# Rescheduling the embedding phase, residual centring, feature-column copies and the last streamed adjacency unit of a two-layer GNN kernel

A Trainium2 kernel in raw Bass, reviewed for correctness before it was run.

## The reference

~~~python
import numpy as np
import jax
import jax.numpy as jnp
def _softmax(x, axis=-1):
    return jax.nn.softmax(x, axis=axis)
def _gelu(x):
    return jax.nn.gelu(x, approximate=True)
def _silu(x):
    return jax.nn.silu(x)
def _sigmoid(x):
    return jax.nn.sigmoid(x)
def _layernorm(x, axis=-1, eps=1e-05):
    m = jnp.mean(x, axis=axis, keepdims=True)
    v = jnp.var(x, axis=axis, keepdims=True)
    return (x - m) / jnp.sqrt(v + eps)
def _scatter_add(tgt, idx, src, axis=0):
    return tgt.at[idx].add(src)
def _segment_sum(src, seg, n):
    return jax.ops.segment_sum(src, seg, n)
kernel_name = 'mk_adj_preln_d2_adj_r2_b9e55c'
def setup_inputs(seed: int=0):
    np.random.seed(seed)
    _w = jnp.asarray
    def _rec_inputs():
        import jax
        import jax.numpy as jnp
        _gk = jax.random.key(seed)
        x = 0.0001732 + 1 * jax.random.normal(jax.random.fold_in(_gk, 1), (5120, 64), jnp.float32)
        _w = (1.0 + jnp.arange(5120, dtype=jnp.float32)) ** (-0.5)
        _w = _w / _w.mean()
        _pij = jnp.clip(0.00078125 * _w[:, None] * _w[None, :], 0.0, 1.0)
        _a = jax.random.uniform(jax.random.fold_in(_gk, 2), (5120, 5120)) < _pij
        _af = _a.astype(jnp.float32)
        _af = _af * jax.random.uniform(jax.random.fold_in(_gk, 3), (5120, 5120), jnp.float32, 0.05, 0.02)
        adj = _af
        return (x, adj)
    x, adj = _rec_inputs()
    def _L0_gnn_setup():
        import jax, jax.numpy as jnp
        import numpy as np
        N_USERS = 2048
        N_ITEMS = 3072
        EMB = 64
        LN_EPS = 1e-05
        key = jax.random.key(seed)
        ks = jax.random.split(key, 10)
        N = N_USERS + N_ITEMS
        ego = jax.random.normal(ks[0], (N, EMB), jnp.float32)
        adj = (jax.random.uniform(ks[1], (N, N), jnp.float32) < 0.01).astype(jnp.float32) * 0.02
        xav = float(np.sqrt(6.0 / (EMB + EMB)))
        W_u = jax.random.uniform(ks[2], (EMB, EMB), jnp.float32, -xav, xav)
        W_i = jax.random.uniform(ks[3], (EMB, EMB), jnp.float32, -xav, xav)
        diag_u = jax.random.uniform(ks[4], (N_USERS,), jnp.float32, 0.99, 1.01)
        diag_i = jax.random.uniform(ks[5], (N_ITEMS,), jnp.float32, 0.99, 1.01)
        par_u = jax.random.uniform(ks[6], (2,), jnp.float32, 0.0, 0.99)
        par_i = jax.random.uniform(ks[7], (2,), jnp.float32, 0.0, 0.99)
        ln_gamma = jnp.ones((EMB,), jnp.float32)
        ln_beta = jnp.zeros((EMB,), jnp.float32)
        return {'ego_embeddings': ego, 'adj': adj, 'W_u': W_u, 'diag_u': diag_u, 'par_u': par_u, 'W_i': W_i, 'diag_i': diag_i, 'par_i': par_i, 'ln_gamma': ln_gamma, 'ln_beta': ln_beta}
    _L0_gnn_all = _L0_gnn_setup()
    _L0_gnn_in = {k: v for k, v in _L0_gnn_all.items() if k in ('W_u', 'diag_u', 'par_u', 'W_i', 'diag_i', 'par_i', 'ln_gamma', 'ln_beta')}
    del _L0_gnn_all
    def _L1_gnn_setup():
        import jax, jax.numpy as jnp
        import numpy as np
        N = 8192
        F_IN = 64
        F_OUT = 64
        key = jax.random.key(seed)
        k1, k2, k3 = jax.random.split(key, 3)
        features = jax.random.normal(k1, (N, F_IN), dtype=jnp.float32)
        adj = jax.random.uniform(k2, (N, N), dtype=jnp.float32)
        W = jax.random.normal(k3, (F_OUT, 2 * F_IN), dtype=jnp.float32)
        return {'features': features, 'adj': adj, 'W': W}
    _L1_gnn_all = _L1_gnn_setup()
    _L1_gnn_in = {k: v for k, v in _L1_gnn_all.items() if k in ('W',)}
    del _L1_gnn_all
    return {'x': x, 'adj': adj, 'L0_gnn_W_u': _L0_gnn_in['W_u'], 'L0_gnn_diag_u': _L0_gnn_in['diag_u'], 'L0_gnn_par_u': _L0_gnn_in['par_u'], 'L0_gnn_W_i': _L0_gnn_in['W_i'], 'L0_gnn_diag_i': _L0_gnn_in['diag_i'], 'L0_gnn_par_i': _L0_gnn_in['par_i'], 'L0_gnn_ln_gamma': _L0_gnn_in['ln_gamma'], 'L0_gnn_ln_beta': _L0_gnn_in['ln_beta'], 'L1_gnn_W': _L1_gnn_in['W']}
def reference(x, adj, L0_gnn_W_u, L0_gnn_diag_u, L0_gnn_par_u, L0_gnn_W_i, L0_gnn_diag_i, L0_gnn_par_i, L0_gnn_ln_gamma, L0_gnn_ln_beta, L1_gnn_W):
    import jax
    import jax.numpy as jnp
    def _L0_gnn_ref(ego_embeddings, adj, W_u, diag_u, par_u, W_i, diag_i, par_i, ln_gamma, ln_beta):
        import jax, jax.numpy as jnp
        import numpy as np
        N_USERS = 2048
        N_ITEMS = 3072
        EMB = 64
        LN_EPS = 1e-05
        nu = diag_u.shape[0]
        res = ego_embeddings
        ego_u = ego_embeddings[:nu]
        ego_i = ego_embeddings[nu:]
        u = par_u[0] * par_u[1] * (diag_u[:, None] * ego_u @ W_u) + ego_u
        i = par_i[0] * par_i[1] * (diag_i[:, None] * ego_i @ W_i) + ego_i
        e = jnp.concatenate([u, i], axis=0)
        h = adj @ (adj.T @ e)
        mu = jnp.mean(h, axis=-1, keepdims=True)
        var = jnp.var(h, axis=-1, keepdims=True)
        out = (h - mu) * jax.lax.rsqrt(var + LN_EPS) * ln_gamma + ln_beta + res
        return out
    def _L1_gnn_ref(features, adj, W):
        import jax, jax.numpy as jnp
        import numpy as np
        N = 8192
        F_IN = 64
        F_OUT = 64
        neigh = jnp.matmul(adj, features)
        deg = jnp.sum(adj, axis=1, keepdims=True) + 1.0
        neigh = neigh / deg
        data = jnp.concatenate([features, neigh], axis=-1)
        return jnp.matmul(data, W.T)
    h = jnp.maximum(_layernorm(x, axis=-1), 0.0)
    x = x + _L0_gnn_ref(h, adj, L0_gnn_W_u, L0_gnn_diag_u, L0_gnn_par_u, L0_gnn_W_i, L0_gnn_diag_i, L0_gnn_par_i, L0_gnn_ln_gamma, L0_gnn_ln_beta)
    h = jnp.maximum(_layernorm(x, axis=-1), 0.0)
    x = x + _L1_gnn_ref(h, adj, L1_gnn_W)
    return x
_drawn_inputs = setup_inputs
def setup_inputs(seed=0):
    import zlib
    import numpy as np
    out = dict(_drawn_inputs(seed))
    spreads = {'L0_gnn_ln_gamma': (1.0, 0.2), 'L0_gnn_ln_beta': (0.0, 0.1)}
    factors = {'L0_gnn_diag_u': 8.0, 'L0_gnn_W_i': 3.483, 'L0_gnn_diag_i': 8.0}
    for name, (base, spread) in spreads.items():
        noise = np.random.default_rng([zlib.crc32(name.encode()), seed]).standard_normal(out[name].shape)
        drawn = base * np.exp(spread * noise) if base else spread * noise
        out[name] = jnp.asarray(drawn.astype(out[name].dtype))
    for name, factor in factors.items():
        out[name] = (out[name] * factor).astype(out[name].dtype)
    return out
~~~

## The kernel before

This version passed the check below.

Parts that the change does not touch are left out, as marked.

~~~python
from contextlib import ExitStack
import concourse.bass as bass
from concourse import mybir
F32 = mybir.dt.float32
ALU = mybir.AluOpType
ACT = mybir.ActivationFunctionType
AX = mybir.AxisListType.X
P = 128
HALF = 64
BLK = 32
EPS = 1e-5
def gnn_kernel(nc, x, adj, w_u, diag_u, par_u, w_i, diag_i, par_i, gamma, beta, w_l1, out):
    N, E = x.shape
    N_USERS = diag_u.shape[0]
    assert E == HALF and w_l1.shape[0] == E
    TILES = N // P
    Q = 4
    GW = Q * P
    GROUPS = N // GW
    CW = 512
    CC = CW // P
    SW = CW // 4
    SUPER = N // (2 * CW)
    TURNS = GROUPS * CC + 1
    BANKS = GROUPS // 2
    CHUNKS = TILES // 8
    CT = 8
    QUARTER = N // 4
    UW = 256
    UNITS = QUARTER // UW
    UC = UW // BLK
    POOL_CHUNKS = [0, 2, 3]
    C1_ORDER = [1, 0, 2, 4, 3]
    assert CC == Q and UNITS * 2 == GROUPS and CW == 2 * UW and N_USERS % (CT * P) == 0
    with ExitStack() as ctx:
        def sb(name, shape):
            return ctx.enter_context(nc.sbuf_tensor(name, shape, F32))
        def bank(name):
            return ctx.enter_context(nc.psum_tensor(name, [P, 512], F32))
        def sem(name):
            return ctx.enter_context(nc.semaphore(name))
# ... lines 42 to 57 left out
        FIRST = [0, 1, 2, 0, 1, 2, 0, 1, 2, 1]
# ... lines 59 to 97 left out
        after = 0
        def place(n):
            nonlocal after
            after += n
# ... lines 102 to 109 left out
        H = [bank(f"H{b}") for b in range(BANKS)]
        TT = bank("TT")
        TA = [bank("TA0"), bank("TA1")]
        mid = [TA[0], TA[1], TT, H[0], H[1]]
        midg = [H[2], H[3], H[4], TA[0], TA[1]]
        x_full = [sem(f"x_full{c}") for c in range(CHUNKS)]
        const_full = sem("const_full")
        wi_full = sem("wi_full")
        late_full = sem("late_full")
        turned_full = [sem(f"turned_full{R}") for R in range(GROUPS)]
        first_full = [sem(f"first_full{k}") for k in range(3)]
        striped_full = [sem(f"striped_full{k}") for k in range(2)]
        strip_full = [sem(f"strip_full{k}") for k in range(2)]
        last_full = sem("last_full")
        unit_full = [sem(f"unit_full{s}") for s in range(UNITS)]
        ident_step = sem("ident_step")
        zeros_ready = sem("zeros_ready")
        zeros_used = sem("zeros_used")
        consts_ready = sem("consts_ready")
        dve_chain = sem("dve_chain")
        pool_chain = sem("pool_chain")
        const_t = sem("const_t")
        late_t = sem("late_t")
        gam_ready = sem("gam_ready")
        late_ready = sem("late_ready")
        res_mid = sem("res_mid")
        mean_psum = sem("mean_psum")
        gc_psum = sem("gc_psum")
# ... lines 138 to 188 left out
        out_v = out.rearrange("(c p) e -> p c e", p=P)
        def both(ap, n):
            return ap.unsqueeze(2).to_broadcast([P, n, E])
        def rows(ap, n):
            return ap.unsqueeze(1).to_broadcast([P, n, E])
        def tiles(k):
            return slice(CT * k, CT * k + CT)
        def strips(eng, g, dst, col, quarter, blocks):
            w = dst.shape[2]
            cols = slice(col + g * quarter, col + g * quarter + w) if isinstance(col, int) \
                else bass.ds(col + g * quarter, w)
            return eng.dma_start(dst[BLK * g:BLK * g + BLK, :, :], a_strip[:, blocks, cols])
        def group_blocks(R):
            n = GW // BLK
            return slice(n * R, n * R + n) if isinstance(R, int) else bass.ds(R * n, n)
        def unit_place(m):
            return unit_t[:, m, :, :] if m < 2 else third_t if m == 2 else unit_t[:, (m - 1) % 2, :, :]
        def turned_place(R, last):
            return last_turned if last and R == GROUPS - 1 else turned_t[:, R % 2]
        def strip_place(R, last):
            return last_strips[R - GROUPS + 2] if last and R >= GROUPS - 2 else strip_t[:, R % 2]
        def turn(R, c):
            return R * CC + c + (1 if R else 0)
        block = ctx.enter_context(nc.Block())
        @block.sync
        def _(sp):
            for k in range(CHUNKS):
                sp.dma_start(xs[:, tiles(k), :], x_v[:, tiles(k), :]).then_inc(x_full[k], 16)
            def load_turned(R, col):
                sp.dma_start(turned[:, R, :, :], a_panel[R][:, :, col]).then_inc(turned_full[R], 16)
# ... lines 219 to 221 left out
            for R in range(GROUPS):
# ... lines 223 to 229 left out
                elif FIRST[R] == 2:
                    sp.wait_ge(h0_ready, CHUNKS)
                sp.dma_start(first_place[FIRST[R]], a_panel[R][:, :, CW:2 * CW]).then_inc(first_full[FIRST[R]], 16)
                if R == 6:
                    sp.wait_ge(h0_ready, CHUNKS)
                    for g in range(2):
                        strips(sp, g, strip_in[:, 0, :, :], CW, SW, group_blocks(0)).then_inc(strip_full[0], 16)
            with sp.Fori(0, SUPER - 1) as i:
                for R in range(GROUPS):
# ... lines 239 to 259 left out
            for R in range(GROUPS):
                if R < GROUPS - 1:
                    sp.wait_ge(strip_t_full, (SUPER - 1) * GROUPS + R)
                    for g in range(2):
                        strips(sp, g, strip_in[:, (R + 1) % 2, :, :], (2 * SUPER - 1) * CW, SW,
                               group_blocks(R + 1)).then_inc(strip_full[(R + 1) % 2], 16)
                if R == 0:
                    for g in range(2):
                        strips(sp, g, last_in, 0, QUARTER, group_blocks(GROUPS - 1))\
                            .then_inc(last_full, 16)
                if R % 2:
                    m = R // 2
                    sp.wait_ge(blocks_t, (SUPER - 1) * TILES + Q * (R + 1))
                    for g in range(2):
                        strips(sp, g, unit_in[:, m, :, :], m * UW, QUARTER, group_blocks(0))\
                            .then_inc(unit_full[m], 16)
            def load_units(R, units=range(UNITS)):
                for v in units:
                    sp.wait_ge(unit_t_full, R * (2 * UNITS) + (2 * (v + 1) - 2 * UNITS))
                    for g in range(2):
                        strips(sp, g, unit_in[:, v, :, :], v * UW, QUARTER, group_blocks(R))\
                            .then_inc(unit_full[v], 16)
            sp.wait_ge(unit_t_full, 3)
            with sp.Fori(1, GROUPS - 1) as R:
                load_units(R)
            load_units(GROUPS - 1, range(1, UNITS))
            for s in range(2):
                sp.wait_ge(stored[s], 16 * (GROUPS // 2))
        @block.gpsimd
        def _(pool):
            pool.memset(ident[:, :], 0.0).then_inc(ident_step, 1)
            pool.memset(zero_w[:, :], 0.0).then_inc(zeros_ready, 1)
            pool.memset(hT[:, 0, :], 0.0).then_inc(zeros_ready, 1)
            pool.memset(center[:, :], 0.0).then_inc(ident_step, 1)
            pool.wait_ge(ident_step, 2)
# ... lines 295 to 297 left out
            for k in range(CHUNKS):
# ... lines 299 to 302 left out
                pool.tensor_tensor(res[:, tiles(k), :], res[:, tiles(k), :], rows(bet[:, :], CT), ALU.add)\
                    .then_inc(res_ready, 1)
            for b in POOL_CHUNKS:
                pool.wait_ge(cr_ready, 2 * b + 2)
# ... lines 307 to 311 left out
            for b in range(BANKS):
                pool.tensor_tensor(xs[:, tiles(b), :], cen[:, tiles(b), :], both(x1_mean[:, tiles(b)], CT), ALU.add)\
                    .then_inc(x1_ready, 1)
            pool.wait_ge(x1_ready, CHUNKS)
            pool.wait_ge(f_ready, CHUNKS)
            for u in range(2):
                pool.tensor_copy(stage[:, u, :, :], f_sb[:, Q * u:Q * u + Q, :]).then_inc(stage_ready, 1)
            def store(R, u):
                pool.wait_ge(obuf_ready, R + 1)
# ... lines 321 to 331 left out
        def _(pe):
            pe.wait_ge(ident_step, 3)
            pe.wait_ge(zeros_ready, 2)
            for R in range(GROUPS):
                a = HALF * (R % 2)
                mm = pe.matmul(H[R // 2][a:a + HALF, :], zero_w[:, :], hT[:, 0, :], start=True, stop=False,
                               skip_group_check=True)
            mm.then_inc(zeros_used, 1)
            pe.wait_ge(const_full, 16 * 6)
            pe.transpose(TA[0][:, 0:TILES], diag[:, :], ident[0:TILES, 0:TILES]).then_inc(const_t, 1)
            pe.wait_ge(consts_ready, 1)
            def embed(k):
                pe.wait_ge(h0_ready, k + 1)
                if k:
                    pe.wait_ge(h0T_ready, k)
                for j in range(Q):
                    pair = h0[:, CT * k + 2 * j:CT * k + 2 * j + 2, :].rearrange("p t e -> p (t e)")
                    mm = pe.transpose(TA[0][:, j * P:(j + 1) * P], pair, ident[:, :])
                mm.then_inc(h0T_psum, 1)
                pe.wait_ge(h0T_ready, k + 1)
                if k:
                    pe.wait_ge(e_ready, k)
                w = w_user if CT * k * P < N_USERS else w_item
                if w is w_item:
                    pe.wait_ge(wi_full, 16 * 2)
                for j in range(Q):
                    mm = pe.matmul(TA[1][:, j * P:(j + 1) * P], h0T[:, j, :], w[:, :], start=True, stop=True)
                mm.then_inc(hw_psum, 1)
            def share_turned(R, q):
                return pe.matmul(TT[0:HALF, :], e_sb[:, Q * R + q, :], turned[:, R, q, :],
                                 start=(R == 0 and q == 0), stop=(R == GROUPS - 1 and q == Q - 1),
                                 skip_group_check=True)
            def share_striped(R, q, place=None):
                place = striped[:, R % 2] if place is None else place
                return pe.matmul(TT[HALF:P, :], e_sb[:, Q * R + q, :], place[:, q, :],
                                 start=(R == 0 and q == 0), stop=(R == GROUPS - 1 and q == Q - 1),
                                 skip_group_check=True)
            def wait_loads(i1, R):
                pe.wait_ge(turned_full[R], i1 * 16)
                pe.wait_ge(striped_full[R % 2], (i1 - 2) * (16 * UNITS) + (16 * (R // 2) + 16))
            def share(i1, R):
                wait_loads(i1, R)
# ... lines 374 to 398 left out
            def add_strip(R, c, last):
# ... lines 400 to 402 left out
                if c == CC - 1:
                    mm.then_inc(sum_ready if last and R == GROUPS - 1 else strip_used, 1)
            def superpanel(i, last=False):
                for R in range(GROUPS):
# ... lines 407 to 435 left out
                if last:
                    for c in range(CC):
                        add_strip(GROUPS - 1, c, last)
                else:
                    wait_loads(i + 2, GROUPS - 1)
                    for c in range(CC):
                        add_strip(GROUPS - 1, c, last)
                        share_turned(GROUPS - 1, c)
                    turn_blocks(i + 1, 0, 0)
                    turn_blocks(i + 1, 0, 1)
                    for q in range(Q):
                        mm = share_striped(GROUPS - 1, q)
                    mm.then_inc(shared, Q)
            embed(0)
            for k in range(CHUNKS):
                if k + 1 < CHUNKS:
                    embed(k + 1)
                pe.wait_ge(e_ready, k + 1)
                if k == CHUNKS - 1:
                    pe.wait_ge(late_full, 16 * 7)
                    pe.transpose(TA[0][:, 0:64], wl[:, :], ident[0:E, 0:E])
                    pe.transpose(TA[0][:, 64:128], wl_sw[:, :], ident[0:E, 0:E])
                    pe.wait_ge(gam_ready, 1)
                    pe.matmul(TA[1][:, 0:P + 2], center[:, :], gam_center[:, :], start=True, stop=True).then_inc(late_t, 1)
                share_first(2 * k)
                share_first(2 * k + 1)
            pe.wait_ge(late_ready, 1)
            turn_blocks(0, 0, 0)
            turn_blocks(0, 0, 1)
            with pe.Fori(0, SUPER - 1) as i:
                superpanel(i)
            superpanel(SUPER - 1, last=True)
            for b in range(BANKS):
                pe.wait_ge(hT_ready, b + 1)
                if b == 3:
# ... lines 471 to 504 left out
                for j in range(2):
                    pe.matmul(TA[1][:, j * P:(j + 1) * P], fT[:, u, j, :], w1T[:, :], start=True, stop=True)
                for q in range(Q):
                    mm = pe.matmul(TA[1][:, (Q + q) * E:(Q + q + 1) * E], nT[:, u, q * P:(q + 1) * P],
                                   w2T[:, :], start=True, stop=True)
                mm.then_inc(out_psum, 1)
            def group_b(R, u, first=False):
                for v in range(UNITS):
                    m = R * UNITS + v
                    place = UNITS * u + v + (0 if isinstance(R, int) and R < 2 else 2 * UNITS)
                    if v == 0 and not first:
                        pe.wait_ge(nT_ready, R - 1)
                    for c in range(UC):
                        if c % (UC // 2) == 0:
                            pe.wait_ge(unit_t_full, m * 2 + (1 + c // (UC // 2)))
                        a = HALF * (c % 2)
                        mm = pe.matmul(H[u][a:a + HALF, :], f_cols[:, UC * v + c, :],
                                       unit_place(place)[:, c, :], start=(v == 0 and c < 2),
                                       stop=(v == UNITS - 1 and c >= UC - 2), skip_group_check=True)
                    mm.then_inc(unit_used, 1)
                    if v == 1:
                        group_out_t(R + 1, u)
                    if v == 3 and not (isinstance(R, int) and R == 0):
                        group_out(R, 1 - u)
            pe.wait_ge(unit_t_full, 3)
            pe.wait_ge(fcols_dve, 1)
            pe.wait_ge(fcols_act, 1)
            group_b(0, 0, first=True)
            group_b(1, 1, first=True)
# ... lines 534 to 538 left out
        def _(act):
# ... lines 540 to 546 left out
            for k in range(CHUNKS):
                act.wait_ge(cen_ready, k + 1)
                act.activation(sq[:, tiles(k), :], cen[:, tiles(k), :], ACT.Square).then_inc(sq_ready, 1)
            act.wait_ge(var_ready, 1)
            act.activation(s2[:, :], s1[:, :], ACT.Sqrt).then_inc(std_ready, 1)
            gamma_col = gamma.rearrange("(e o) -> e o", o=1)
            for dst, src in [(gam[0:E, :], gamma_col), (gam[E:P, :], gamma_col), (bet[:, :], beta.partition_broadcast(P)),
                             (wl[:, 0:E], w_l1[:, 0:E]), (wl[:, E:], w_l1[:, E:]),
                             (wl_sw[:, 0:E], w_l1[:, E:]), (wl_sw[:, E:], w_l1[:, 0:E])]:
                act.dma_start(dst, src).then_inc(late_full, 16)
            def degrees(i2, R, q0, n, first=False):
                for q in range(q0, q0 + n):
                    if not first or R:
                        act.wait_ge(deg_striped, Q * R + q - (Q - 1) if first else i2 * (TILES // 2) + (Q * R + q - (Q - 1)))
                    place = degp[:, i2 + 1, Q * R + q:Q * R + q + 1] if isinstance(i2, int) else \
                        degp[:, bass.ds(i2 + 1, 1), Q * R + q:Q * R + q + 1].rearrange("p a b -> p (a b)")
# ... lines 563 to 565 left out
            def to_sbuf(i, R, c, last=False):
                k = turn(R, c)
                act.wait_ge(blocks_t, i * TILES + (CC * R + c + 1))
                if c == 0 and last and R == GROUPS - 1:
                    act.wait_ge(res_ready, CHUNKS)
                elif c == 0 and R >= 2:
                    act.wait_ge(turned_used, i * GROUPS + (R - 1))
                act.copy(turned_place(R, last)[:, c, :], TA[k % 2][:, :]).then_inc(turn_full, 1)
            def superpanel(i, last=False):
                act.wait_ge(deg_striped, i * TILES + TILES)
                for R in range(GROUPS):
# ... lines 577 to 579 left out
                    if R and not last:
                        act.wait_ge(striped_full[(R - 1) % 2], i * (16 * UNITS) + (16 * ((R - 1) // 2) + 16))
                        degrees(i * 2 + 2, R - 1, 0, 2)
                    to_sbuf(i, R, 2, last)
# ... lines 584 to 590 left out
                    if not (last and R == GROUPS - 1):
                        if R:
                            act.wait_ge(strip_t_full, i * GROUPS + R)
                        for g in range(2, 4):
                            strips(act, g, strip_in[:, (R + 1) % 2, :, :],
                                   i * (2 * CW) + (CW if R < GROUPS - 1 else 3 * CW), SW,
                                   group_blocks((R + 1) % GROUPS)).then_inc(strip_full[(R + 1) % 2], 16)
                    if last and R == 0:
                        act.wait_ge(shared, SUPER * TILES)
# ... lines 600 to 609 left out
                if not last:
                    act.wait_ge(striped_full[(GROUPS - 1) % 2], i * (16 * UNITS) + 16 * UNITS)
                    degrees(i * 2 + 2, GROUPS - 1, 0, Q)
                    to_sbuf(i + 1, 0, 0)
                    to_sbuf(i + 1, 0, 1)
            act.wait_ge(zeros_used, 1)
            for k in range(CHUNKS + 1):
                if k < CHUNKS:
                    act.wait_ge(h0T_psum, k + 1)
                    if k:
                        act.wait_ge(hw_psum, k)
                    act.copy(h0T[:, :, :], TA[0][:, :].rearrange("p (j r) -> p j r", j=Q)).then_inc(h0T_ready, 1)
                for R in range(2 * k - 2, 2 * k):
                    if R >= 0:
                        act.wait_ge(first_full[FIRST[R]], 16 * (FIRST[:R].count(FIRST[R]) + 1))
                        degrees(0, R, 0, Q, first=True)
            for g in range(2, 4):
                strips(act, g, strip_in[:, 0, :, :], CW, SW, group_blocks(0)).then_inc(strip_full[0], 16)
            to_sbuf(0, 0, 0)
            to_sbuf(0, 0, 1)
# ... lines 630 to 633 left out
            for b in range(BANKS):
                act.copy(hT[:, b, :], H[b][:, :]).then_inc(hT_ready, 1)
            for b in range(BANKS):
                act.wait_ge(hc_psum, b + 1)
# ... lines 638 to 642 left out
            for v in range(2):
                act.wait_ge(unit_t_full, 3 + v)
                for g in range(2, 4):
                    strips(act, g, unit_in[:, v, :, :], v * UW, QUARTER, group_blocks(1)).then_inc(unit_full[v], 16)
            for b in C1_ORDER:
                if b in POOL_CHUNKS:
                    act.wait_ge(c1_pool, POOL_CHUNKS.index(b) + 1)
                else:
                    act.wait_ge(c1_ready, 1 + sum(a not in POOL_CHUNKS for a in range(b)))
                act.activation(sq[:, tiles(b), :], cen[:, tiles(b), :], ACT.Square).then_inc(c1sq_ready, 1)
            act.wait_ge(c1var_ready, 1)
            act.activation(s2[:, :], s1[:, :], ACT.Sqrt).then_inc(c1std_ready, 1)
            for g in range(2):
                act.wait_ge(f_ready, g + 2)
                for q in range(4):
                    cp = act.copy(f_cols[BLK * g:BLK * g + BLK, :, :].rearrange("p (a q) e -> p a q e", q=4)[:, :, q, :],
                                  f_sb[BLK * q:BLK * q + BLK, 10 * g:10 * g + 10, :])
            cp.then_inc(fcols_act, 1)
            def group_b(R, u, loads=range(UNITS), first=False):
                for v in range(UNITS):
                    if v in loads:
                        act.wait_ge(unit_t_full, R * (2 * UNITS) + 2 * (v + 1))
                        for g in range(2, 4):
                            strips(act, g, unit_in[:, v, :, :], v * UW, QUARTER, group_blocks(R + 1))\
                                .then_inc(unit_full[v], 16)
                    if v == 2:
                        act.wait_ge(fT_psum, R + 1)
                        if not first:
                            act.wait_ge(out_psum, R - 1)
                        act.copy(fT[:, u, :, :], TA[0][:, 0:2 * P].rearrange("p (j r) -> p j r", j=2))\
                            .then_inc(fT_ready, 1)
                act.wait_ge(unit_used, R * UNITS + UNITS)
                act.copy(nT[:, u, :], H[u][:, :]).then_inc(nT_ready, 1)
            group_b(0, 0, loads=range(2, UNITS), first=True)
            group_b(1, 1, first=True)
# ... lines 678 to 683 left out
        def _(dve):
            chain = [0]
            def link(ins):
                chain[0] += 1
                ins.then_inc(dve_chain, 1)
                dve.wait_ge(dve_chain, chain[0])
            def inverse(t):
                link(dve.reciprocal(rs[:, t], s2[:, t]))
# ... lines 692 to 701 left out
            link(dve.tensor_tensor(center[:, :], center[:, :], ident[:, :], ALU.add))
            def degrees(i2, i1, R):
                dve.wait_ge(turned_full[R], i1 * 16)
                place = degp[:, i2, Q * R:Q * R + Q] if isinstance(i2, int) else \
                    degp[:, bass.ds(i2, 1), Q * R:Q * R + Q].rearrange("p j q -> p (j q)")
                dve.tensor_reduce(place, turned[:, R, :, :], AX, ALU.add).then_inc(deg_turned, Q)
            for k in range(CHUNKS):
                dve.wait_ge(x_full[k], 16)
                dve.tensor_reduce(s1[:, tiles(k)], xs[:, tiles(k), :], AX, ALU.add).then_inc(dve_chain, 1)
            chain[0] += CHUNKS
            dve.wait_ge(dve_chain, chain[0])
            link(dve.tensor_scalar(s1[:, :], s1[:, :], 1.0 / E, None, ALU.mult))
            for k in range(CHUNKS):
                dve.tensor_tensor(cen[:, tiles(k), :], xs[:, tiles(k), :], both(s1[:, tiles(k)], CT), ALU.subtract)\
                    .then_inc(cen_ready, 1)
            dve.wait_ge(cen_ready, CHUNKS)
            for k in range(CHUNKS):
                dve.wait_ge(sq_ready, k + 1)
                dve.tensor_reduce(s1[:, tiles(k)], sq[:, tiles(k), :], AX, ALU.add).then_inc(dve_chain, 1)
            chain[0] += CHUNKS
            dve.wait_ge(dve_chain, chain[0])
            dve.tensor_scalar(s1[:, :], s1[:, :], 1.0 / E, EPS, ALU.mult, ALU.add).then_inc(var_ready, 1)
            dve.wait_ge(std_ready, 1)
            inverse(slice(0, TILES))
            for k in range(CHUNKS):
                dve.scalar_tensor_tensor(h0[:, tiles(k), :], cen[:, tiles(k), :], 0.0, both(rs[:, tiles(k)], CT),
                                         ALU.max, ALU.mult).then_inc(h0_ready, 1)
                if k == 0:
                    dve.wait_ge(const_t, 1)
                    dve.wait_ge(const_full, 16 * 6)
                    link(dve.tensor_tensor(parp[:, :], par[:, 0:4:2], par[:, 1:4:2], ALU.mult))
                    NU = N_USERS // P
# ... lines 734 to 737 left out
            for k in range(CHUNKS):
# ... lines 739 to 744 left out
                dve.tensor_tensor(e_sb[:, tiles(k), :], e_sb[:, tiles(k), :], h0[:, tiles(k), :], ALU.add)\
                    .then_inc(e_ready, 1)
            def transpose_half(src, k, half):
                c = slice(half * (UC // 2), (half + 1) * (UC // 2))
                cols = slice(half * (UW // 2), (half + 1) * (UW // 2))
                dve.transpose(unit_place(k)[:, c, :].rearrange("p c (b k) -> p b c k", k=BLK),
                              src[:, :, cols].rearrange("p b (c k) -> p b c k", k=BLK)).then_inc(unit_t_full, 1)
            def transpose_unit(src, k):
                for half in range(2):
                    transpose_half(src, k, half)
            def superpanel(i, last=False):
# ... lines 756 to 759 left out
                for R in range(GROUPS):
                    dve.wait_ge(strip_full[R % 2], i * (64 * UNITS) + (64 * (R // 2) + 64))
                    if R >= 2 and not (last and R >= GROUPS - 2):
                        dve.wait_ge(strip_used, i * GROUPS + (R - 1))
                    dve.transpose(strip_place(R, last).rearrange("p c (b k) -> p b c k", k=BLK),
                                  strip_in[:, R % 2, :, :].rearrange("p b (c k) -> p b c k", k=BLK))\
                        .then_inc(strip_t_full, 1)
                    if R and not last:
                        degrees(i * 2 + 2, i + 2, R - 1)
                    if last and R == 1:
                        dve.wait_ge(deg_turned, SUPER * TILES)
                        dve.wait_ge(deg_striped, SUPER * TILES)
                        link(dve.tensor_reduce(rdeg[:, :], degp[:, :, :].rearrange("p j c -> p c j"), AX, ALU.add))
                        link(dve.tensor_scalar(rdeg[:, :], rdeg[:, :], 1.0, None, ALU.add))
                        link(dve.reciprocal(rdeg[:, :], rdeg[:, :]))
                    if last and R == GROUPS - 2:
                        dve.wait_ge(unit_full[0], 64)
                        dve.wait_ge(turned_used, SUPER * GROUPS - 2)
                        transpose_half(unit_in[:, 0, :, :], 0, 1)
                        dve.wait_ge(unit_full[1], 64)
                        dve.wait_ge(strip_used, SUPER * GROUPS - 3)
                        transpose_half(unit_in[:, 1, :, :], 1, 0)
                if not last:
                    degrees(i * 2 + 2, i + 2, GROUPS - 1)
            dve.wait_ge(late_full, 16 * 7)
            link(dve.memset(gam_center[:, P:P + 2], 0.0))
            link(dve.tensor_scalar(gam_center[:, 0:P], center[:, :], gam[:, 0:1], None, ALU.mult))
            link(dve.tensor_scalar(gam_center[0:E, P:P + 1], gam[0:E, :], 1.0 / E, None, ALU.mult))
            dve.tensor_scalar(gam_center[E:P, P + 1:P + 2], gam[E:P, :], 1.0 / E, None, ALU.mult).then_inc(gam_ready, 1)
            for k in range(CHUNKS):
                dve.wait_ge(res_ready, k + 1)
                dve.tensor_reduce(res_mean[:, tiles(k)], res[:, tiles(k), :], AX, ALU.add).then_inc(dve_chain, 1)
            chain[0] += CHUNKS
            dve.wait_ge(dve_chain, chain[0])
            link(dve.tensor_scalar(res_mean[:, :], res_mean[:, :], 1.0 / E, None, ALU.mult))
            for k in range(CHUNKS):
                dve.tensor_tensor(res[:, tiles(k), :], res[:, tiles(k), :], both(res_mean[:, tiles(k)], CT),
                                  ALU.subtract).then_inc(res_mid, 1)
            dve.wait_ge(late_t, 1)
            link(dve.tensor_copy(w1T[0:E, 0:E], TA[0][0:E, 0:64]))
            link(dve.tensor_copy(w1T[E:P, E:P], TA[0][E:P, 64:128]))
            link(dve.tensor_copy(w2T[0:E, :], TA[0][0:E, 64:128]))
            link(dve.tensor_copy(w2T[E:P, :], TA[0][E:P, 0:64]))
            dve.tensor_copy(turn_center[:, :], TA[1][:, 0:P + 2]).then_inc(late_ready, 1)
            for R in range(2 * CHUNKS - 4, GROUPS):
                degrees(0, 1, R)
            with dve.Fori(0, SUPER - 1) as i:
                superpanel(i)
            superpanel(SUPER - 1, last=True)
            dve.wait_ge(turned_used, SUPER * GROUPS - 1)
            transpose_half(unit_in[:, 0, :, :], 0, 0)
            dve.wait_ge(strip_used, SUPER * GROUPS - 2)
            transpose_half(unit_in[:, 1, :, :], 1, 1)
            for b in range(BANKS):
                dve.wait_ge(hsq_ready, b + 1)
                dve.tensor_reduce(s1[:, tiles(b)], sq[:, tiles(b), :], AX, ALU.add).then_inc(dve_chain, 1)
            chain[0] += BANKS
            dve.wait_ge(dve_chain, chain[0])
            dve.tensor_scalar(s1[:, :], s1[:, :], 1.0 / E, EPS, ALU.mult, ALU.add).then_inc(hvar_ready, 1)
            dve.wait_ge(hstd_ready, 1)
            inverse(slice(0, TILES))
            dve.wait_ge(res_mid, CHUNKS)
            for b in range(BANKS):
                dve.wait_ge(gc_psum, b + 1)
                for h in range(2):
                    th = slice(CT * b + Q * h, CT * b + Q * h + Q)
                    dve.tensor_tensor(cen[:, th, :], midg[b][:, :].rearrange("p (q h e) -> p h q e", q=Q, h=2)[:, h],
                                      both(rs[:, th], Q), ALU.mult).then_inc(cr_ready, 1)
                if b not in POOL_CHUNKS:
                    dve.wait_ge(cr_ready, 2 * b + 2)
# ... lines 830 to 832 left out
            for n, b in enumerate(C1_ORDER):
                dve.wait_ge(c1sq_ready, n + 1)
                dve.tensor_reduce(s1[:, tiles(b)], sq[:, tiles(b), :], AX, ALU.add).then_inc(dve_chain, 1)
            chain[0] += BANKS
            dve.wait_ge(dve_chain, chain[0])
            dve.tensor_scalar(s1[:, :], s1[:, :], 1.0 / E, EPS, ALU.mult, ALU.add).then_inc(c1var_ready, 1)
            dve.wait_ge(mean_psum, 1)
            link(dve.tensor_tensor(x1_mean[:, :].rearrange("p (b h q) -> p b h q", b=BANKS, h=2),
                                   TT[:, 0:2 * BANKS * Q].rearrange("p (b q h) -> p b h q", b=BANKS, h=2),
                                   rs[:, :].rearrange("p (b h q) -> p b h q", b=BANKS, h=2), ALU.mult))
            dve.tensor_tensor(x1_mean[:, :], x1_mean[:, :], res_mean[:, :], ALU.add).then_inc(x1_mean_ready, 1)
            dve.wait_ge(x1_mean_ready, 1)
            dve.wait_ge(c1std_ready, 1)
            inverse(slice(0, TILES))
            for b in range(BANKS):
                t = tiles(b)
                dve.scalar_tensor_tensor(f_sb[:, t, :], cen[:, t, :], 0.0, both(rs[:, t], CT), ALU.max,
                                         ALU.mult).then_inc(f_ready, 1)
            dve.wait_ge(f_ready, CHUNKS)
            for g in range(2, 4):
                for q in range(4):
                    cp = dve.tensor_copy(f_cols[BLK * g:BLK * g + BLK, :, :].rearrange("p (a q) e -> p a q e", q=4)[:, :, q, :],
                                         f_sb[BLK * q:BLK * q + BLK, 10 * g:10 * g + 10, :])
            cp.then_inc(fcols_dve, 1)
            def group_out(R1, R_half, u, first=False):
                cols = TA[1][:, :].rearrange("p (w q e) -> p w q e", q=Q, w=2)
                dve.wait_ge(out_psum, R1)
                if not (isinstance(R1, int) and R1 == 1):
                    dve.wait_ge(obuf_ready, R1 - 1)
                t = slice(Q * R1 - Q, Q * R1) if isinstance(R1, int) else bass.ds(R1 * Q - Q, Q)
                dve.tensor_tensor(o1[:, :, :], cols[:, 1, :, :], both(rdeg[:, t], Q), ALU.mult)\
                    .then_inc(o1_ready, 1)
                dve.tensor_tensor(o2[:, :, :], cols[:, 0, :, :], xs[:, t, :], ALU.add).then_inc(o2_ready, 1)
                dve.wait_ge(o1_ready, R1)
                dve.wait_ge(o2_ready, R1)
                if not first:
                    dve.wait_ge(stored[u], R_half * 16)
                dve.tensor_tensor(obuf[:, u, :, :], o1[:, :, :], o2[:, :, :], ALU.add).then_inc(obuf_ready, 1)
            def units_ahead(R, u, loads, n=UNITS):
                for w in range(2, 2 + n):
                    resident = isinstance(R, int) and R * UNITS + w == (GROUPS - 1) * UNITS
                    if resident:
                        dve.wait_ge(last_full, 64)
                    else:
                        dve.wait_ge(unit_full[w % UNITS], loads + w // UNITS * 64)
                    place = UNITS * u + w + (0 if isinstance(R, int) and R < 2 else 2 * UNITS)
                    if place > 4:
                        dve.wait_ge(unit_used, R * UNITS + (w - 1))
                    elif place > 2:
                        dve.wait_ge(unit_used, w - 2)
                    transpose_unit(last_in if resident else unit_in[:, w % UNITS, :, :], place)
            dve.wait_ge(mean_psum, 1)
            dve.wait_ge(c1_pool, len(POOL_CHUNKS))
            dve.wait_ge(c1_ready, BANKS - len(POOL_CHUNKS))
            units_ahead(0, 0, 64)
            units_ahead(1, 1, 128)
            group_out(1, 0, 0, first=True)
            units_ahead(2, 0, 192)
            group_out(2, 0, 1, first=True)
            with dve.Fori(1, GROUPS // 2 - 2) as it:
                units_ahead(it * 2 + 1, 1, it * 128 + 128)
                group_out(it * 2 + 1, it, 0)
                units_ahead(it * 2 + 2, 0, it * 128 + 192)
                group_out(it * 2 + 2, it, 1)
            for R in range(GROUPS - 3, GROUPS):
                units_ahead(R, R % 2, 64 * (R + 1), n=UNITS if R < GROUPS - 1 else UNITS - 2)
                group_out(R, (R - 1) // 2, (R - 1) % 2)
            group_out(GROUPS, GROUPS // 2 - 1, 1)
_INS = ['x', 'adj', 'L0_gnn_W_u', 'L0_gnn_diag_u', 'L0_gnn_par_u', 'L0_gnn_W_i', 'L0_gnn_diag_i',
        'L0_gnn_par_i', 'L0_gnn_ln_gamma', 'L0_gnn_ln_beta', 'L1_gnn_W']
_OUTS = [((5120, 64), 'float32')]
def kernel(**inputs):
    import numpy as _np
    import concourse.bacc as _bacc
    from concourse import mybir as _mybir
# ... lines 908 to 910 left out
    for name in _INS:
        a = _np.ascontiguousarray(inputs[name])
        arrays[f"in_{name}_dram"] = a
        args.append(nc.dram_tensor(f"in_{name}_dram", a.shape, _mybir.dt.from_np(a.dtype), kind="ExternalInput").ap())
    for i, (shape, dtype) in enumerate(_OUTS):
        dt = _mybir.dt.from_np(_np.dtype(dtype))
        args.append(nc.dram_tensor(f"out_{i}_dram", shape, dt, kind="ExternalOutput").ap())
# ... lines 918 to 922 left out
~~~

## The change

The change shortens stalls at the phase boundaries of the kernel. On the tensor engine, each chunk's transpose and weight product are split so that the product runs between two shared-panel products. The vector engine's residual centring moves into the last superpanel, and two degree reductions move up. The feature columns are copied in two spans, so the second-layer products can start once the first sixteen columns exist. The last adjacency unit is loaded as two halves with their own semaphores, so its first transpose need not wait for the whole unit.

~~~diff
--- before.py
+++ after.py
@@ -120,8 +120,9 @@
         first_full = [sem(f"first_full{k}") for k in range(3)]
         striped_full = [sem(f"striped_full{k}") for k in range(2)]
         strip_full = [sem(f"strip_full{k}") for k in range(2)]
         last_full = sem("last_full")
+        half_full = [sem("half_full0"), sem("half_full1")]
         unit_full = [sem(f"unit_full{s}") for s in range(UNITS)]
         ident_step = sem("ident_step")
         zeros_ready = sem("zeros_ready")
         zeros_used = sem("zeros_used")
@@ -200,8 +201,14 @@
             return eng.dma_start(dst[BLK * g:BLK * g + BLK, :, :], a_strip[:, blocks, cols])
         def group_blocks(R):
             n = GW // BLK
             return slice(n * R, n * R + n) if isinstance(R, int) else bass.ds(R * n, n)
+        F_SPANS = [(0, 2 * UC // 4), (2 * UC // 4, TILES // 4)]
+        def f_columns(copy, g, q, a, b):
+            return copy(f_cols[BLK * g:BLK * g + BLK, :, :].rearrange("p (a q) e -> p a q e", q=4)[:, a:b, q, :],
+                        f_sb[BLK * q:BLK * q + BLK, TILES // 4 * g + a:TILES // 4 * g + b, :])
+        def half_in(half):
+            return unit_in[:, UNITS - 1, :, half * UW // 2:(half + 1) * UW // 2]
         def unit_place(m):
             return unit_t[:, m, :, :] if m < 2 else third_t if m == 2 else unit_t[:, (m - 1) % 2, :, :]
         def turned_place(R, last):
             return last_turned if last and R == GROUPS - 1 else turned_t[:, R % 2]
@@ -281,9 +288,14 @@
                             .then_inc(unit_full[v], 16)
             sp.wait_ge(unit_t_full, 3)
             with sp.Fori(1, GROUPS - 1) as R:
                 load_units(R)
-            load_units(GROUPS - 1, range(1, UNITS))
+            load_units(GROUPS - 1, range(1, UNITS - 1))
+            sp.wait_ge(unit_t_full, 2 * UNITS * (GROUPS - 1))
+            for half in range(2):
+                for g in range(2):
+                    strips(sp, g, half_in(half), (UNITS - 1) * UW + half * UW // 2, QUARTER, group_blocks(GROUPS - 1))\
+                        .then_inc(half_full[half], 16)
             for s in range(2):
                 sp.wait_ge(stored[s], 16 * (GROUPS // 2))
         @block.gpsimd
         def _(pool):
@@ -339,16 +351,17 @@
             mm.then_inc(zeros_used, 1)
             pe.wait_ge(const_full, 16 * 6)
             pe.transpose(TA[0][:, 0:TILES], diag[:, :], ident[0:TILES, 0:TILES]).then_inc(const_t, 1)
             pe.wait_ge(consts_ready, 1)
-            def embed(k):
+            def turn_h0(k):
                 pe.wait_ge(h0_ready, k + 1)
                 if k:
                     pe.wait_ge(h0T_ready, k)
                 for j in range(Q):
                     pair = h0[:, CT * k + 2 * j:CT * k + 2 * j + 2, :].rearrange("p t e -> p (t e)")
                     mm = pe.transpose(TA[0][:, j * P:(j + 1) * P], pair, ident[:, :])
                 mm.then_inc(h0T_psum, 1)
+            def times_w(k):
                 pe.wait_ge(h0T_ready, k + 1)
                 if k:
                     pe.wait_ge(e_ready, k)
                 w = w_user if CT * k * P < N_USERS else w_item
@@ -445,20 +458,23 @@
                     turn_blocks(i + 1, 0, 1)
                     for q in range(Q):
                         mm = share_striped(GROUPS - 1, q)
                     mm.then_inc(shared, Q)
-            embed(0)
+            turn_h0(0)
+            times_w(0)
             for k in range(CHUNKS):
                 if k + 1 < CHUNKS:
-                    embed(k + 1)
+                    turn_h0(k + 1)
                 pe.wait_ge(e_ready, k + 1)
                 if k == CHUNKS - 1:
                     pe.wait_ge(late_full, 16 * 7)
                     pe.transpose(TA[0][:, 0:64], wl[:, :], ident[0:E, 0:E])
                     pe.transpose(TA[0][:, 64:128], wl_sw[:, :], ident[0:E, 0:E])
                     pe.wait_ge(gam_ready, 1)
                     pe.matmul(TA[1][:, 0:P + 2], center[:, :], gam_center[:, :], start=True, stop=True).then_inc(late_t, 1)
                 share_first(2 * k)
+                if k + 1 < CHUNKS:
+                    times_w(k + 1)
                 share_first(2 * k + 1)
             pe.wait_ge(late_ready, 1)
             turn_blocks(0, 0, 0)
             turn_blocks(0, 0, 1)
@@ -510,8 +526,11 @@
                 mm.then_inc(out_psum, 1)
             def group_b(R, u, first=False):
                 for v in range(UNITS):
                     m = R * UNITS + v
+                    if first and R == 0 and v == 2:
+                        pe.wait_ge(fcols_dve, 2)
+                        pe.wait_ge(fcols_act, 2)
                     place = UNITS * u + v + (0 if isinstance(R, int) and R < 2 else 2 * UNITS)
                     if v == 0 and not first:
                         pe.wait_ge(nT_ready, R - 1)
                     for c in range(UC):
@@ -651,18 +670,24 @@
                     act.wait_ge(c1_ready, 1 + sum(a not in POOL_CHUNKS for a in range(b)))
                 act.activation(sq[:, tiles(b), :], cen[:, tiles(b), :], ACT.Square).then_inc(c1sq_ready, 1)
             act.wait_ge(c1var_ready, 1)
             act.activation(s2[:, :], s1[:, :], ACT.Sqrt).then_inc(c1std_ready, 1)
-            for g in range(2):
-                act.wait_ge(f_ready, g + 2)
-                for q in range(4):
-                    cp = act.copy(f_cols[BLK * g:BLK * g + BLK, :, :].rearrange("p (a q) e -> p a q e", q=4)[:, :, q, :],
-                                  f_sb[BLK * q:BLK * q + BLK, 10 * g:10 * g + 10, :])
-            cp.then_inc(fcols_act, 1)
+            for a, b in F_SPANS:
+                for g in range(2):
+                    act.wait_ge(f_ready, (TILES // 4 * g + b - 1) // CT + 1)
+                    for q in range(4):
+                        cp = f_columns(act.copy, g, q, a, b)
+                cp.then_inc(fcols_act, 1)
             def group_b(R, u, loads=range(UNITS), first=False):
                 for v in range(UNITS):
                     if v in loads:
                         act.wait_ge(unit_t_full, R * (2 * UNITS) + 2 * (v + 1))
+                    if v in loads and isinstance(R, int) and R == GROUPS - 2 and v == UNITS - 1:
+                        for half in range(2):
+                            for g in range(2, 4):
+                                strips(act, g, half_in(half), (UNITS - 1) * UW + half * UW // 2, QUARTER,
+                                       group_blocks(GROUPS - 1)).then_inc(half_full[half], 16)
+                    elif v in loads:
                         for g in range(2, 4):
                             strips(act, g, unit_in[:, v, :, :], v * UW, QUARTER, group_blocks(R + 1))\
                                 .then_inc(unit_full[v], 16)
                     if v == 2:
@@ -771,8 +796,18 @@
                         dve.wait_ge(deg_striped, SUPER * TILES)
                         link(dve.tensor_reduce(rdeg[:, :], degp[:, :, :].rearrange("p j c -> p c j"), AX, ALU.add))
                         link(dve.tensor_scalar(rdeg[:, :], rdeg[:, :], 1.0, None, ALU.add))
                         link(dve.reciprocal(rdeg[:, :], rdeg[:, :]))
+                    if last and R == 3:
+                        for k in range(CHUNKS):
+                            dve.wait_ge(res_ready, k + 1)
+                            dve.tensor_reduce(res_mean[:, tiles(k)], res[:, tiles(k), :], AX, ALU.add).then_inc(dve_chain, 1)
+                        chain[0] += CHUNKS
+                        dve.wait_ge(dve_chain, chain[0])
+                        link(dve.tensor_scalar(res_mean[:, :], res_mean[:, :], 1.0 / E, None, ALU.mult))
+                        for k in range(CHUNKS):
+                            dve.tensor_tensor(res[:, tiles(k), :], res[:, tiles(k), :], both(res_mean[:, tiles(k)], CT),
+                                              ALU.subtract).then_inc(res_mid, 1)
                     if last and R == GROUPS - 2:
                         dve.wait_ge(unit_full[0], 64)
                         dve.wait_ge(turned_used, SUPER * GROUPS - 2)
                         transpose_half(unit_in[:, 0, :, :], 0, 1)
@@ -785,24 +820,17 @@
             link(dve.memset(gam_center[:, P:P + 2], 0.0))
             link(dve.tensor_scalar(gam_center[:, 0:P], center[:, :], gam[:, 0:1], None, ALU.mult))
             link(dve.tensor_scalar(gam_center[0:E, P:P + 1], gam[0:E, :], 1.0 / E, None, ALU.mult))
             dve.tensor_scalar(gam_center[E:P, P + 1:P + 2], gam[E:P, :], 1.0 / E, None, ALU.mult).then_inc(gam_ready, 1)
-            for k in range(CHUNKS):
-                dve.wait_ge(res_ready, k + 1)
-                dve.tensor_reduce(res_mean[:, tiles(k)], res[:, tiles(k), :], AX, ALU.add).then_inc(dve_chain, 1)
-            chain[0] += CHUNKS
-            dve.wait_ge(dve_chain, chain[0])
-            link(dve.tensor_scalar(res_mean[:, :], res_mean[:, :], 1.0 / E, None, ALU.mult))
-            for k in range(CHUNKS):
-                dve.tensor_tensor(res[:, tiles(k), :], res[:, tiles(k), :], both(res_mean[:, tiles(k)], CT),
-                                  ALU.subtract).then_inc(res_mid, 1)
+            degrees(0, 1, 2 * CHUNKS - 4)
+            degrees(0, 1, 2 * CHUNKS - 3)
             dve.wait_ge(late_t, 1)
             link(dve.tensor_copy(w1T[0:E, 0:E], TA[0][0:E, 0:64]))
             link(dve.tensor_copy(w1T[E:P, E:P], TA[0][E:P, 64:128]))
             link(dve.tensor_copy(w2T[0:E, :], TA[0][0:E, 64:128]))
             link(dve.tensor_copy(w2T[E:P, :], TA[0][E:P, 0:64]))
             dve.tensor_copy(turn_center[:, :], TA[1][:, 0:P + 2]).then_inc(late_ready, 1)
-            for R in range(2 * CHUNKS - 4, GROUPS):
+            for R in range(2 * CHUNKS - 2, GROUPS):
                 degrees(0, 1, R)
             with dve.Fori(0, SUPER - 1) as i:
                 superpanel(i)
             superpanel(SUPER - 1, last=True)
@@ -850,10 +878,9 @@
                                          ALU.mult).then_inc(f_ready, 1)
             dve.wait_ge(f_ready, CHUNKS)
             for g in range(2, 4):
                 for q in range(4):
-                    cp = dve.tensor_copy(f_cols[BLK * g:BLK * g + BLK, :, :].rearrange("p (a q) e -> p a q e", q=4)[:, :, q, :],
-                                         f_sb[BLK * q:BLK * q + BLK, 10 * g:10 * g + 10, :])
+                    cp = f_columns(dve.tensor_copy, g, q, *F_SPANS[0])
             cp.then_inc(fcols_dve, 1)
             def group_out(R1, R_half, u, first=False):
                 cols = TA[1][:, :].rearrange("p (w q e) -> p w q e", q=Q, w=2)
                 dve.wait_ge(out_psum, R1)
@@ -867,25 +894,36 @@
                 dve.wait_ge(o2_ready, R1)
                 if not first:
                     dve.wait_ge(stored[u], R_half * 16)
                 dve.tensor_tensor(obuf[:, u, :, :], o1[:, :, :], o2[:, :, :], ALU.add).then_inc(obuf_ready, 1)
-            def units_ahead(R, u, loads, n=UNITS):
-                for w in range(2, 2 + n):
+            def units_ahead(R, u, loads, frm=0, upto=UNITS):
+                for w in range(2 + frm, 2 + upto):
                     resident = isinstance(R, int) and R * UNITS + w == (GROUPS - 1) * UNITS
+                    final = isinstance(R, int) and R * UNITS + w == GROUPS * UNITS - 1
                     if resident:
                         dve.wait_ge(last_full, 64)
-                    else:
+                    elif not final:
                         dve.wait_ge(unit_full[w % UNITS], loads + w // UNITS * 64)
                     place = UNITS * u + w + (0 if isinstance(R, int) and R < 2 else 2 * UNITS)
                     if place > 4:
                         dve.wait_ge(unit_used, R * UNITS + (w - 1))
                     elif place > 2:
                         dve.wait_ge(unit_used, w - 2)
-                    transpose_unit(last_in if resident else unit_in[:, w % UNITS, :, :], place)
+                    if final:
+                        for half in range(2):
+                            dve.wait_ge(half_full[half], 64)
+                            transpose_half(unit_in[:, w % UNITS, :, :], place, half)
+                    else:
+                        transpose_unit(last_in if resident else unit_in[:, w % UNITS, :, :], place)
             dve.wait_ge(mean_psum, 1)
             dve.wait_ge(c1_pool, len(POOL_CHUNKS))
             dve.wait_ge(c1_ready, BANKS - len(POOL_CHUNKS))
-            units_ahead(0, 0, 64)
+            units_ahead(0, 0, 64, upto=1)
+            for g in range(2, 4):
+                for q in range(4):
+                    cp = f_columns(dve.tensor_copy, g, q, *F_SPANS[1])
+            cp.then_inc(fcols_dve, 1)
+            units_ahead(0, 0, 64, frm=1)
             units_ahead(1, 1, 128)
             group_out(1, 0, 0, first=True)
             units_ahead(2, 0, 192)
             group_out(2, 0, 1, first=True)
@@ -894,9 +932,9 @@
                 group_out(it * 2 + 1, it, 0)
                 units_ahead(it * 2 + 2, 0, it * 128 + 192)
                 group_out(it * 2 + 2, it, 1)
             for R in range(GROUPS - 3, GROUPS):
-                units_ahead(R, R % 2, 64 * (R + 1), n=UNITS if R < GROUPS - 1 else UNITS - 2)
+                units_ahead(R, R % 2, 64 * (R + 1), upto=UNITS if R < GROUPS - 1 else UNITS - 2)
                 group_out(R, (R - 1) // 2, (R - 1) % 2)
             group_out(GROUPS, GROUPS // 2 - 1, 1)
 _INS = ['x', 'adj', 'L0_gnn_W_u', 'L0_gnn_diag_u', 'L0_gnn_par_u', 'L0_gnn_W_i', 'L0_gnn_diag_i',
         'L0_gnn_par_i', 'L0_gnn_ln_gamma', 'L0_gnn_ln_beta', 'L1_gnn_W']
~~~

## The check

The check is the build for the chip, then a run in the instruction-level simulator with its race detector on. The run must end, and the outputs must be finite and agree with the reference within bounds. The ways it can end:

A. it passes
B. a data race: two accesses to the same memory (SBUF, PSUM or DRAM) that nothing orders, a PSUM bank conflict among them
C. a semaphore race: a wait that different increments can meet, or an increment or clear that is not ordered with a wait and can change what the wait sees
D. deadlock or hang: instructions wait on each other for ever, whether the build finds the cycle, the simulator stops, or the run times out
E. NaN or inf turns up in an output or on the way
F. wrong values: finite, but they differ from the reference by more than the check allows
G. a read of memory that was never written or still holds another tile's data, or an access out of bounds
H. the build refuses the kernel: no space, an operand or instruction that the hardware rules do not allow, or a check of the builder such as low-precision accumulation
I. the chip stops the program with an error

## The review, before the run

Numbers used: TILES 40, GROUPS 10, UNITS 5, UC 8, CHUNKS 5, SUPER 5, Q 4.

**Last unit in halves.**
- Only unit 49 meets `R * UNITS + w == GROUPS * UNITS - 1`, at R=9, w=4. With `upto=UNITS - 2` the loop runs w=2..4, so it is reached once.
- Each `half_full` gets two DMAs from SP (g 0, 1) and two from ACT (g 2, 3). That makes 64, which is the amount waited for.
- Both issuers first wait for `unit_t_full` ≥ 90, which is unit 44, the previous tenant of `unit_in[:, 4]`.
- The ACT branch needs a Python integer R=8. Unit 45 comes from `last_in`, so ACT must skip v=0 there, and R=8 therefore has to be its own call outside the loop. Were it inside, `half_full` would stop at 32.
- `unit_full[4]` is last waited for at 576, which is nine loads, and it still receives nine.
- `half * UW // 2` gives 0 and 128. These are the columns that `transpose_half` reads, and the largest source column is 5119.
- While half 0 is read, half 1 may still be arriving. The bytes are disjoint but interleaved by row.

**Feature columns.**
- The spans are a=0..3 and a=4..9, hence columns 0..15 and 16..39. v=0 and v=1 read columns 0..15 only. PE waits for 2 on both semaphores before v=2.
- The ACT waits evaluate to 1, 2, 2, 3. Tiles 0–3, 10–13, 4–9 and 14–19 need exactly those chunks.
- The second DVE span follows only w=2, which goes to `third_t`. It precedes w=3, which waits for `unit_used` 1. PE reaches that after v=0, so there is no cycle.
- The `frm=1` call resumes at w=3, so the transpose order and counts are unchanged.

**Tensor engine order.**
- `times_w(k+1)` still waits for `h0T_ready` k+2 and `e_ready` k+1. ACT's next overwrite of `h0T` waits for `hw_psum`.
- `share_first(2k)` now precedes `times_w(k+1)`. The previous user of its slot is R=2k-3, and the ACT degrees of that group need only `hw_psum` k-1. No cycle arises.
- The late transposes into `TA[0]` follow `times_w(4)`, which waited for the fifth ACT copy. The late matmul into `TA[1]` follows `e_ready` 5.
- The product writes `TA[1]`, while the shared panels accumulate in `TT`, so no accumulation bit is disturbed.

**Degrees 6 and 7 before `late_t`.** `gam_ready` is already signalled. PE has run `share_first(7)` before it issues the late matmul, so those loads are needed earlier anyway. The order of `deg_turned` increments stays 0..9.

**Residual centring in the last superpanel.**
- The chain counter is only used with `last=True`, outside the hardware loop, so its values stay static.
- Pool's residual work depends on nothing in the superpanels, so waiting for `res_ready` cannot hang.
- `res_mid` is still waited for before `cr_ready`, which orders the pool's later additions.
- `res` and `res_mean` had to survive all superpanels before this change, so the later write meets no other owner.

**Least trusted place.** DVE formerly waited for `res_ready` before `late_ready`. That ordered the pool's residual reads, presumably of `xs` and `h0`, before every superpanel write behind `late_ready`. That edge now arrives only at R=3 of the last superpanel.
- A buffer first written earlier that shares those bytes would race, and the allocation lines are not shown.
- `last_turned` has its own `act.wait_ge(res_ready, CHUNKS)`. `last_strips` is written by DVE at R=8 and R=9, after the new wait.
- `strip_in` and the third first-pass slot are guarded only by `h0_ready`. They already could not hold data that the pool reads after it.
- `turned_t` and `strip_t` remain, among others. A size estimate (about 198 KiB for the large buffers with `strip_in` sharing `cen` and `sq`) leaves room for both to be separate.

Arithmetic and summation order are unchanged, and two more semaphores are affordable.

Chances: A 86%, B 7%, C 1%, D 3%, E 0.5%, F 1%, G 0.5%, H 0.7%, I 0.3%.

Forecast: A

## The result

The version passed the check.

## Which parts matter

Each of these was run through the same check:

- the change without its part at lines 461 to 660 (from `share_first(2 * k + 1)`) of the kernel before: deadlocked ("DeadlockException: Deadlock detected! / simulate(): machine quiescent with 11 timeline(s) still parked — deadlock: /   core 0 I-2123: parked on SemWait { wait: SyncWait { sync_type: semaphore, id: 155, ant_name: Some("hw_psum"), wait_mode: sem_ge_imm, wait_value: Some(2), wait_reg: None }, receive_overhead_ns: 8 }")
- the change without its part at lines 665 to 797 (from `for g in range(2, 4):`) of the kernel before: deadlocked ("DeadlockException: Deadlock detected! / simulate(): machine quiescent with 41 timeline(s) still parked — deadlock: /   core 0 I-1443: parked on DeviceAcquire { device: Engine { engine: PE, component: WAIT_STAGE }, role: OTHER, parts: DeviceParts { mask: 65535, mode: 0 } }")

## Why

**Split transpose and product.** Every edge that `embed` held is kept.
- `turn_h0` still waits for `h0T_ready` before it overwrites `TA[0]`. `times_w` still waits for `e_ready` before it overwrites `TA[1]`.
- ACT overwrites the single `h0T` only after `act.wait_ge(hw_psum, k)`.
- `times_w(k + 1)` needs ACT's copy k+1. That copy needs `h0T_psum` k+2, from the `turn_h0(k + 1)` earlier in the same trip, and `hw_psum` k+1, from the trip before (for k = 0, from the `times_w(0)` ahead of the loop). No wait points forward.

The first part-out run shows what the inserted call carries. That part also held PE's second-span waits and ACT's two-span copies. Without it `times_w` is called for chunk 0 only, so `hw_psum` stops at 1. The tool reports an instruction parked on `hw_psum` with wait value 2. No later instruction can supply that increment, so it is a missing producer and not a cycle.

**Degrees.** `degrees` adds 4 to `deg_turned` each time. Before the loop the calls for groups 6 to 9 are printed, and those for groups 0 to 5 must stand in left-out lines. With those 10 and the 40 that run inside the loop the total is 200. That is exactly what `dve.wait_ge(deg_turned, SUPER * TILES)` needs.

The second part-out run dropped three edits: the ACT half branch, the inserted centring, and the replacement of the old centring by the calls for groups 6 and 7.
- The later loop still began at `2 * CHUNKS - 2`, so groups 6 and 7 were never reduced before the loop. `deg_turned` could reach only 192.
- DVE is both waiter and only producer there. Its wait comes after its last possible increment, so it can never pass.
- `half_full` would also have stopped at 32 against a wait for 64, later in DVE's order.

The printed message names only the PE wait stage. It does not say which wait stopped the machine first; left-out waits on `deg_turned` may have come earlier. It also says nothing about the moved centring by itself.

**Last unit in halves.** SP and ACT each put two DMAs on each of `half_full0` and `half_full1`, so each reaches 64. Both issuers wait for 90 transposes, which covers unit 44, the previous tenant of `unit_in[:, UNITS - 1]`. The ACT branch needs a Python integer R equal to 8. Its call is left out, but the passing run reached DVE's waits for 64, so the branch was emitted.

One semaphore shared by both halves would have been a small slip. As the Trainium skill's DMA page (DMA: Bandwidth & Descriptors) says, increments of a second DMA in flight can fill the count of the first. Not run.

**Feature columns.** Spans (0, 4) and (4, 10) give columns 0–15 and 16–39. The products for v 0 and 1 read only the first. PE waits for 2 on `fcols_dve` and `fcols_act` before v 2.

DVE's second span stands after unit w=2, which waits for no `unit_used`. Had it come after the whole of `units_ahead(0, 0, 64)`, DVE would first meet w=5, place 5, which waits for `unit_used` 4. PE would be earlier, at v 2, with `unit_used` at 2 and waiting for that span: a cycle. Not run.

**Centring in the last superpanel.** The code sits under `last`, outside the hardware loop, so `chain` stays a static count. `dve.wait_ge(res_mid, CHUNKS)` still precedes the use of `res`. The move drops the old edge from `res_ready` to `late_ready`. The pass under the race detector shows that no access in this run depended on it. Why no buffer needed it is not settled, because the allocations are left out.

## On a chip

Each half row is 128 fp32 values, or 512 bytes, which is exactly the size below which the skill's DMA page says the engine does a read-modify-write. The pass leaves open how the chip behaves and how fast it is when half 0 is transposed while half 1 lands in the adjacent bytes; nothing shown measures this.

## The review in hindsight

The forecast was right. The counting steps decided it: "That makes 64, which is the amount waited for", the ACT `f_ready` values 1, 2, 2, 3, and "The second DVE span follows only w=2", which closes a place where the split copies could have made a cycle. The inference that ACT's R=8 "has to be its own call outside the loop" is borne out by the pass, since `half_full` could not otherwise reach 64.

One step is weak. The lost edge from `res_ready` to `late_ready` was closed with "A size estimate (about 198 KiB for the large buffers" and the word "presumably". No printed line supports that sum. The review rightly kept this as its least trusted place with 7% on a race; the race detector closed it, not the argument.

On degrees, the review checked the order "0..9" but did not add up the total against the wait for 200. The second part-out run removed two of those calls, and the total could then no longer be met.

## What to carry to other kernels

When a helper is split in two or a loop's range is divided between two places, add up the increments over all call sites and compare the total with every wait. Both part-out runs left such a call missing and deadlocked. When work is moved later, list the orderings that its old position gave to other engines as a side effect, and find what now gives each one. When one load becomes two pieces that are waited for separately, give each piece its own semaphore, since counts from two DMAs in flight can mix.
